# A change to a kernel

A Trainium2 kernel in Tile for eight cores. Each change is traced through the code before it is run; then its result is given, and at the end why.

## The inputs

From the reference program:

~~~python
kernel_name = 'mk_xattn_seq_d1_seqx_r4_edb9d5'
~~~

The reference program's inputs, by name, type and shape, before any split over the cores:

~~~text
x: bfloat16 [8, 256, 256]
ctx_1024: bfloat16 [8, 256, 256]
mask_BxSxS2_fk0: bfloat16 [8, 256, 256]
L0_xattn_Wq: bfloat16 [256, 256]
L0_xattn_bq: bfloat16 [256]
L0_xattn_Wk: bfloat16 [256, 256]
L0_xattn_bk: bfloat16 [256]
L0_xattn_Wv: bfloat16 [256, 256]
L0_xattn_bv: bfloat16 [256]
L0_xattn_Wo: bfloat16 [256, 256]
L0_xattn_bo: bfloat16 [256]
L0_xattn_Wg: bfloat16 [256, 256]
L0_xattn_bg: bfloat16 [256]
L0_xattn_W1: bfloat16 [1024, 256]
L0_xattn_b1: bfloat16 [1024]
L0_xattn_W2: bfloat16 [256, 1024]
L0_xattn_b2: bfloat16 [256]
L0_xattn_g1: bfloat16 [256]
L0_xattn_be1: bfloat16 [256]
L0_xattn_g2: bfloat16 [256]
L0_xattn_be2: bfloat16 [256]
~~~

## The kernel

This version passes the check below.

~~~python
from contextlib import ExitStack
import concourse.bass as bass
import concourse.tile as tile
from concourse import mybir
from concourse.masks import make_identity
from concourse.libnrt import CoreAddress, get_dma_mask_from_physical
from concourse.replica_groups import logical_to_physical_core_id
F32 = mybir.dt.float32
BF = mybir.dt.bfloat16
ACT = mybir.ActivationFunctionType
ALU = mybir.AluOpType
ENG = mybir.EngineType
PFX = "L0_xattn_"
GROUPS = [list(range(8))]
LOW, MIN_RC, MAX_RC = 1.0e-34, 1.0e-34, 1.0e33
SHIFT = -74.0
def mask_to_rank0(rank):
    return get_dma_mask_from_physical(logical_to_physical_core_id(rank, 0), logical_to_physical_core_id(0, 0))
def input_shard_spec():
    b = (("core_a", "core_b", "hbm"), None, None)
    return {"x": b, "ctx_1024": b, "mask_BxSxS2_fk0": b}
def kernel(tc, ins, outs):
    nc = tc.nc
    out = outs[0]
    W = {k: ins[PFX + k] for k in ("Wq", "bq", "Wk", "bk", "Wv", "bv", "Wo", "bo", "Wg", "bg", "W1", "b1", "W2", "b2", "g1", "be1", "g2", "be2")}
    with ExitStack() as st:
        cp = st.enter_context(tc.sbuf_pool(name="const", bufs=1))
        wk = st.enter_context(tc.sbuf_pool(name="work", bufs=2))
        pp = st.enter_context(tc.sbuf_pool(name="pexp", bufs=4))
        ps = st.enter_context(tc.psum_pool(name="ps", bufs=1))
        res = cp.tile([128, 2, 256], BF, name="res")
        with tc.manual_schedule(engines={ENG.Pool, ENG.PE, ENG.Activation, ENG.DVE}):
            last, good, redo = compute(nc, tc, ins, W, cp, wk, pp, ps, res)
        tc.hold_ready_signals(GROUPS, behind=last.ins)
        res2 = cp.tile([128, 2, 256], BF, name="res2")
        ok = nc.values_load(good[0:1, 0:1], min_val=0, max_val=1)
        with tc.If(ok < 1):
            redo(res2)
        fine = nc.values_load(good[0:1, 0:1], engines=(ENG.Pool, ENG.SP), min_val=0, max_val=1)
        with tc.If(fine < 1):
            nc.sync.dma_start(out=res[:], in_=res2[:])
        every = [cp.tile([128, 8, 256], BF, name=f"every{s}") for s in range(2)]
        n_inc = sum(bin(mask_to_rank0(r)).count("1") for r in range(1, 8))
        with tc.collective(replica_groups=GROUPS, shared_outs=[e[:] for e in every], sems=2) as cc:
            for arm in tc.SwitchCoreId([ENG.Pool, ENG.SP], n=512):
                rank = arm.logical % 8
                if rank == 0:
                    cc.wait_entry_barrier(synchronizes=[e[:] for e in every])
                    nc.sync.dma_start(out=out[0].rearrange("(s p) d -> p s d", p=128), in_=res[:])
                    for s in range(2):
                        cc.wait_inc(cc.sems[s], n_inc, acquire=[every[s][:]])
                        nc.sync.dma_start(out=out[1:8, s * 128:(s + 1) * 128, :].rearrange("b p d -> p b d"), in_=every[s][:, 1:8, :])
                else:
                    base = arm.logical - rank
                    tp = logical_to_physical_core_id(base, arm.node_id_4)
                    tgt = CoreAddress.from_physical(tp)
                    for s in range(2):
                        cc.remote_dma(every[s][:, rank, :], res[:, s, :], remote_sem=cc.sems[s], pid=tgt.pnc, routing_id=tgt.rid,
                                      dma_engine_mask=get_dma_mask_from_physical(arm.pa.phys, tp))
def compute(nc, tc, ins, W, cp, wk, pp, ps, res):
    V, A, P, T = nc.vector, nc.scalar, nc.gpsimd, nc.tensor
    mm = T.matmul
    x_sb = cp.tile([128, 2, 256], BF, name="x_sb")
    nc.sync.dma_start(out=x_sb[:, 0, :], in_=ins["x"][0, :128, :])
    A.dma_start(out=x_sb[:, 1, :], in_=ins["x"][0, 128:, :])
    m_sb = cp.tile([128, 2, 256], BF, name="m_sb")
    A.preload_act_table_set("natural_log_exp_and_others")
    A.dma_start(out=m_sb[:], in_=ins["mask_BxSxS2_fk0"][0].rearrange("(s p) t -> p s t", p=128))
    WT = {}
    for n, src, kk, oo in (("Wq", W["Wq"][:, :], 2, 256), ("Wk", W["Wk"][:, :], 2, 256), ("Wv", W["Wv"][:, :], 2, 256), ("Wo", W["Wo"][:, :], 2, 256),
                           ("ctx", ins["ctx_1024"][0], 2, 256), ("Wg", W["Wg"][:, :], 2, 256), ("W1", W["W1"][:, :], 2, 1024)):
        WT[n] = cp.tile([128, kk, oo], BF, name=n + "T")
        nc.sync.dma_start_transpose(out=WT[n][:], in_=src)
    count = [0]
    def bank(i, shape, dt, name):
        count[0] += 1
        return ps.tile(shape, dt, name=f"{name}_{count[0]}", offset=int(2048 * i))
    z = cp.tile([128, 128], BF, name="z")
    V.memset(z[:], 0.0)
    def keep_busy(*widths, b=0):
        wps = bank(b, [128, 4, 128], F32, "wps")
        for w in widths:
            mm(wps[:, :w, :], lhsT=z[:], rhs=z[:, None, :].to_broadcast([128, w, 128]), start=True, stop=True)
    keep_busy(4, 4, 4, 4, 4, 4, 2)
    iot = cp.tile([128, 8], mybir.dt.int32, name="iot")
    P.iota(iot[:], pattern=[[-16, 8]], base=0, channel_multiplier=1)
    par = [cp.tile([n, 128], BF, name=f"par{g}") for g, n in enumerate((4, 12, 128))]
    V.memset(par[2][:], 0.0)
    bt = cp.tile([128, 1792], BF, name="bt")
    V.memset(bt[:], 0.0)
    BO = {"bv": 0, "bo": 256, "b2": 512, "b1": 768}
    rows = {"g1": (0, 0), "be1": (0, 2), "bq": (2, 0), "g2": (1, 0), "be2": (1, 2), "b1": (1, 4)}
    def load_par(n):
        g, r = rows[n]
        P.dma_start(out=par[g][r:r + W[n].shape[0] // 128, :], in_=W[n][:].rearrange("(k p) -> k p", p=128))
    def load_bias(n):
        P.dma_start(out=bt[0:1, BO[n]:BO[n] + W[n].shape[0]], in_=W[n][:].rearrange("(o d) -> o d", o=1))
    for n in ("g1", "be1", "bq"):
        load_par(n)
    ident = cp.tile([128, 128], BF, name="ident")
    make_identity(nc, ident[:])
    va = cp.tile([128, 2, 16, 17], BF, name="va")
    low = cp.tile([128, 8, 17], BF, name="low")
    def pool_loads(names):
        for n in names:
            if n == "bg":
                P.dma_start(out=bt[1:2, 256:512], in_=W["bg"][:].rearrange("(o d) -> o d", o=1))
            elif n in rows:
                load_par(n)
            else:
                load_bias(n)
    def pool_constants():
        P.memset(va[:, :, :, 16:17], 1.0)
        P.memset(low[:], 0.0)
        P.memset(low[0:1, :, 16:17], LOW)
    pool_loads(("bv",))
    pm = cp.tile([128, 8], F32, name="pm")
    ge = cp.tile([128, 8], F32, name="ge")
    V.tensor_scalar(ge[:], iot[:], 0, None, op0=ALU.is_ge)
    V.tensor_scalar(pm[:], iot[:], 15, None, op0=ALU.is_le)
    V.tensor_tensor(pm[:], pm[:], ge[:], op=ALU.mult)
    par_eo = cp.tile([128, 2], F32, name="par_eo")
    V.tensor_reduce(par_eo[:], pm[:].rearrange("p (g e) -> p e g", e=2), axis=mybir.AxisListType.X, op=ALU.add)
    c_neg1e9 = cp.tile([128, 1], F32, name="c_neg1e9")
    V.memset(c_neg1e9[:], -1.0e9)
    c_eps = cp.tile([128, 1], F32, name="c_eps")
    V.memset(c_eps[:], 1e-5)
    ones = cp.tile([128, 128], BF, name="ones")
    V.memset(ones[:], 1.0)
    over = cp.tile([128, 1], BF, name="over")
    V.memset(over[:], -1.0 / 128)
    sel2 = cp.tile([128, 128], BF, name="sel2")
    def bias(ps, n):
        mm(ps, lhsT=sel2[:], rhs=bt[:, BO[n]:BO[n] + 256], start=True, stop=False)
    def biasT(ps, n, o, first):
        mm(ps, lhsT=bt[:, BO[n] + o:BO[n] + o + 128], rhs=sel2[:, :ps.shape[-1]], start=first, stop=False)
    mv = cp.tile([128, 2, 2], F32, name="mv1")
    st1 = cp.tile([128, 2, 6], F32, name="st1")
    rstd1 = cp.tile([128, 2, 1], F32, name="rstd1")
    def ln1_stats(s):
        V.bn_stats(st1[:, s, :], x_sb[:, s, :])
    def ln1_aggr(s):
        V.bn_aggr(mv[:, s, :], st1[:, s, :])
        A.activation(rstd1[:, s, :], mv[:, s, 1:2], ACT.Ln, bias=c_eps[:], scale=1.0)
    def ln1_exp(s):
        A.activation(rstd1[:, s, :], rstd1[:, s, :], ACT.Exp, scale=-0.5)
    mneg = cp.tile([128, 2, 256], BF, name="mneg")
    ln1_stats(0)
    V.tensor_scalar(sel2[:], iot[:, 0:1].to_broadcast([128, 128]), 1, None, op0=ALU.is_le)
    ln1_aggr(0)
    ln1_exp(0)
    ln1_stats(1)
    ln1_aggr(1)
    pool_loads(("bo", "bg", "g2", "be2", "b1"))
    for n in ("b1", "b2"):
        nc.sync.dma_start(out=bt[0:1, BO[n]:BO[n] + W[n].shape[0]], in_=W[n][:].rearrange("(o d) -> o d", o=1))
    WT["W2"] = cp.tile([128, 8, 256], BF, name="W2T")
    nc.sync.dma_start_transpose(out=WT["W2"][:], in_=W["W2"][:, :])
    pool_constants()
    wT = cp.tile([128, 2, 256], BF, name="wT")
    mq_ps = bank(4, [128, 516], BF, "mq_ps")
    mT_ps = mq_ps[:, 0:512].rearrange("p (q t s) -> p q t s", q=2, t=2)
    def turn_mask(q):
        for t in range(2):
            T.transpose(mT_ps[:, q, t, :], m_sb[:, q, t * 128:(t + 1) * 128], ident[:])
    prm = [cp.tile([128, n], F32, name=f"prm{g}") for g, n in enumerate((4, 12, 2))]
    pps = [None, None, None]
    def tr_prm(g):
        n = par[g].shape[0]
        if g == 2:
            pps[g] = bank(1, [128, 4], F32, "xs")[:]
            mm(pps[g][:, 2:4], lhsT=par[g][:], rhs=ident[:, 0:2], start=True, stop=True)
            return
        pps[g] = bank(5 - g, [128, n], BF, "pps")[:]
        T.transpose(pps[g], par[g][:], ident[:n, :n])
    def make_prm(g):
        if g == 0:
            A.activation(prm[g][:], pps[g], ACT.Identity)
        else:
            V.tensor_copy(prm[g][:], pps[g][:, 2:4] if g == 2 else pps[g])
    def col(n, i):
        g, r = rows[n]
        return prm[g][:, r + i:r + i + 1]
    tr_prm(0)
    keep_busy(3)
    make_prm(0)
    ln1_exp(1)
    seen = cp.tile([128, 4], F32, name="seen")
    A.activation(seen[:], prm[0][:], ACT.Identity)
    xh = cp.tile([128, 2, 256], BF, name="xh")
    psT = [[bank(6 - 4 * s + k, [128, 128], BF, "psT") for k in range(2)] for s in range(2)]
    xnT = cp.tile([128, 2, 256], BF, name="xnT")
    kT = cp.tile([128, 2, 256], BF, name="kT")
    qm = cp.tile([128, 2, 2, 256], BF, name="qm")
    def ln1(s):
        V.tensor_scalar(xh[:, s, :], x_sb[:, s, :], mv[:, s, 0:1], rstd1[:, s, :], op0=ALU.subtract, op1=ALU.mult)
    def ln1_turn(s):
        for k in range(2):
            T.transpose(psT[s][k][:], xh[:, s, k * 128:(k + 1) * 128], ident[:])
    def ln1_evac(s, k):
        if k == 0:
            A.activation(xnT[:, 0, s * 128:(s + 1) * 128], psT[s][0][:], ACT.Identity, bias=col("be1", 0), scale=col("g1", 0))
        else:
            V.tensor_scalar(xnT[:, 1, s * 128:(s + 1) * 128], psT[s][1][:], col("g1", 1), col("be1", 1), op0=ALU.mult, op1=ALU.add)
    def proj(o, n, m, ss=slice(0, 256)):
        for k in range(2):
            mm(o, lhsT=WT[n][:, k, m * 128:(m + 1) * 128], rhs=xnT[:, k, ss], start=(k == 0), stop=(k == 1))
    def proj_k(o, m, ss=slice(0, 256), start=True, stop=False):
        for k in range(2):
            mm(o, lhsT=WT["Wk"][:, k, m * 128:(m + 1) * 128], rhs=xnT[:, k, ss], start=start and k == 0, stop=stop and k == 1)
    def mean_off(o, m, start=False, stop=True):
        for k in range(2):
            mm(o, lhsT=WT["Wk"][:, k, m * 128:(m + 1) * 128], rhs=xm[:, k:k + 1].to_broadcast([128, o.shape[-1]]),
               start=start and k == 0, stop=stop and k == 1)
    xg = cp.tile([128, 2], F32, name="xg")
    xm = cp.tile([128, 2], BF, name="xm")
    ln1(0)
    ln1_turn(0)
    tr_prm(2)
    for k in range(2):
        mm(pps[2][:, k:k + 1], lhsT=xh[:, 0, k * 128:(k + 1) * 128], rhs=over[:], start=True, stop=True)
    turn_mask(0)
    ln1(1)
    ln1_turn(1)
    ln1_evac(0, 0)
    ln1_evac(0, 1)
    make_prm(2)
    V.tensor_tensor(xg[:], pps[2][:, 0:2], prm[0][:, 0:2], op=ALU.mult)
    V.tensor_tensor(xm[:], xg[:], prm[0][:, 2:4], op=ALU.subtract)
    ln1_evac(1, 0)
    ln1_evac(1, 1)
    q00 = bank(0, [128, 128], F32, "q")
    q1 = bank(7, [128, 256], F32, "q")
    k0 = [bank((5, 1)[t], [128, 128], F32, "k") for t in range(2)]
    kq = bank(6, [128, 384], F32, "kq")
    k1, q01 = kq[:, 0:256], kq[:, 256:384]
    proj(q00[:], "Wq", 0, slice(0, 128))
    def make_qm(m, q, s0, n):
        V.scalar_tensor_tensor(qm[:, m, :, s0:s0 + n], q[:, None, :].to_broadcast([128, 2, n]), col("bq", m),
                               par_eo[:, :, None].to_broadcast([128, 2, n]), op0=ALU.add, op1=ALU.mult)
    make_qm(0, q00[:], 0, 128)
    proj_k(k0[0][:], 0, slice(0, 128))
    mean_off(k0[0][:], 0)
    turn_mask(1)
    A.activation(kT[:, 0, 0:128], k0[0][:], ACT.Identity)
    A.activation(wT[:].rearrange("p t (q s) -> p q t s", q=2), mT_ps[:], ACT.Exp, bias=c_neg1e9[:], scale=1.0e9)
    proj_k(k0[1][:], 0, slice(128, 256))
    mean_off(k0[1][:], 0)
    proj(q1[:], "Wq", 1)
    vps = bank(7, [128, 2, 256], F32, "v_")
    def make_v(t):
        bias(vps[:, t, :], "bv")
        for k in range(2):
            mm(vps[:, t, :], lhsT=xnT[:, k, t * 128:(t + 1) * 128], rhs=WT["Wv"][:, k, :], start=False, stop=(k == 1))
    V.tensor_copy(kT[:, 0, 128:256], k0[1][:])
    make_qm(1, q1[:, 0:128], 0, 128)
    scs, pvs, pw = {}, {}, {}
    ON_PE = (3, 7)
    SPLIT = {7: (5, 7)}
    PAIR = (2, 4, 2, 5, 0, 2, 0)
    def scores(*pieces, ts=(0, 1)):
        for c, i in pieces:
            if 0 not in ts:
                continue
            scs.setdefault(c, [None, None])
            if c in SPLIT:
                scs[c][i] = bank(SPLIT[c][i], [128, 2, 2, 128], F32, "sc")[:]
            elif c == 0:
                if i == 0:
                    sc = [bank(2 - 2 * t, [128, 2, 512], F32, "sc") for t in range(2)]
                    scs[c] = [[sc[t][:, i, 0:256] for t in range(2)] for i in range(2)] + [sc]
            elif i == 0:
                sc = bank(PAIR[c], [128, 2, 2, 2, 128], F32, "sc")
                scs[c] = [sc[:, 0], sc[:, 1], sc]
        for t in ts:
            for c, i in pieces:
                s, m, r = c // 4, c % 4 // 2, 64 * (c % 2) + 32 * i
                mm(scs[c][i][t].rearrange("p (e s) -> p e s", e=2) if c == 0 else scs[c][i][:, t], lhsT=kT[r:r + 32, m, t * 128:(t + 1) * 128], rhs=qm[r:r + 32, m, :, s * 128:(s + 1) * 128],
                   start=c not in ON_PE or t == 0, stop=c not in ON_PE)
    def mask_on_pe(c, halves=(0, 1)):
        s = c // 4
        for i in halves:
            for t in range(2):
                mm(scs[c][i][:, t], lhsT=mneg[:, s, t * 128:(t + 1) * 128], rhs=ident[:, None, :].to_broadcast([128, 2, 128]),
                   start=False, stop=(t == 1))
    def fill(s, n):
        for _ in range(n):
            mm(X[s]["pr"][:], lhsT=z[:], rhs=x_sb[:, s, :], start=False, stop=False)
    def expo(c):
        pw[c] = pp.tile([128, 2, 4, 128], BF, name="p")
        if c == 0:
            for t in range(2):
                A.activation(pw[c][:, t].rearrange("p (i e) s -> p i (e s)", i=2), scs[c][2][t][:, :, 0:256], ACT.Exp, bias=SHIFT, scale=0.25)
        elif c in SPLIT:
            for i in range(2):
                A.activation(pw[c][:, :, 2 * i:2 * i + 2], scs[c][i], ACT.Exp, bias=SHIFT, scale=0.25)
        else:
            A.activation(pw[c][:].rearrange("p t (i e) s -> p i t (e s)", i=2), scs[c][2][:].rearrange("p i t e s -> p i t (e s)"),
                         ACT.Exp, bias=SHIFT, scale=0.25)
    masked = {}
    def mul(c, ts=slice(0, 2), eng=V, js=slice(0, 4)):
        if c not in masked:
            masked[c] = pp.tile([128, 2, 4, 128], BF, name="pw")
        w, s = masked[c], c // 4
        return eng.tensor_tensor(w[:, ts, js], pw[c][:, ts, js], wT[:, ts, None, s * 128:(s + 1) * 128].to_broadcast(
            [128, ts.stop - ts.start, js.stop - js.start, 128]), op=ALU.mult)
    def pv0(s, half):
        t = bank(((7, 6), (2, 0))[s][half], [128, 8, 17], F32, "pv")
        mm(t[:], lhsT=sel2[:], rhs=low[:], start=True, stop=False)
        pvs[s, half] = t[:]
    def pvm(c, js=range(4), ts=(0, 1), end=True):
        s, c4 = c // 4, c % 4
        p = masked.get(c, pw[c])
        for j in js:
            for t in ts:
                h = 4 * c4 + j
                last = end and j == 3 and t == 1 and c4 % 2 == 1
                mm(pvs[s, h // 8][:, h % 8, :], lhsT=p[:, t, j, :], rhs=va[:, t, h, :], start=False, stop=last)
    X = [{}, {}]
    def pre(s, half):
        ss = slice(s * 128, (s + 1) * 128)
        if half == 0:
            X[s]["pr"] = bank(4 - s, [128, 256], F32, "pr")
            bias(X[s]["pr"][:], "bo")
            mm(X[s]["pr"][:], lhsT=ident[:], rhs=x_sb[:, s, :], start=False, stop=False)
        else:
            for k in range(2):
                mm(X[s]["pr"][:], lhsT=WT["ctx"][:, k, ss], rhs=WT["Wg"][:, k, :], start=False, stop=False)
    def norm(s, halves=(0, 1), between=lambda: None):
        if 0 in halves:
            X[s]["o"] = wk.tile([128, 16, 16], BF, name="o")
            X[s]["rc"] = wk.tile([128, 16, 1], F32, name="rc")
        o, rc = X[s]["o"], X[s]["rc"]
        pieces = [(slice(8 * i, 8 * i + 8), pvs[s, i]) for i in halves]
        for hs, pv in pieces:
            V.reciprocal(rc[:, hs], pv[:, :, 16:17])
            between()
            V.tensor_tensor(o[:, hs], pv[:, :, 0:16], rc[:, hs].to_broadcast([128, hs.stop - hs.start, 16]), op=ALU.mult)
    def oT(s, ks=(0, 1)):
        if 0 in ks:
            X[s]["oT_ps"] = [None, None]
            X[s]["oT"] = wk.tile([128, 2, 128], BF, name="oT")
            if s == 0:
                X[s]["oT_both"] = bank(6, [128, 2, 128], BF, "oT_ps")
        of = X[s]["o"][:].rearrange("p h d -> p (h d)")
        for k in ks:
            X[s]["oT_ps"][k] = X[s]["oT_both"][:, k, :] if s == 0 else bank((2, 0)[k], [128, 128], BF, "oT_ps")[:]
            T.transpose(X[s]["oT_ps"][k], of[:, k * 128:(k + 1) * 128], ident[:])
    def oT_evac(s, ks=(0, 1)):
        if s == 0:
            V.tensor_copy(X[s]["oT"][:], X[s]["oT_both"][:])
            return
        for k in ks:
            if k == 0:
                A.activation(X[s]["oT"][:, k], X[s]["oT_ps"][k], ACT.Identity)
            else:
                V.tensor_copy(X[s]["oT"][:, k], X[s]["oT_ps"][k])
    def wo(s, ks=(0, 1)):
        for k in ks:
            mm(X[s]["pr"][:], lhsT=X[s]["oT"][:, k, :], rhs=WT["Wo"][:, k, :], start=False, stop=(k == 1))
    def stats(s):
        st6 = X[s]["st6"] = wk.tile([128, 6], F32, name="st6")
        V.bn_stats(st6[:], X[s]["pr"][:])
    def aggr(s):
        X[s]["mv"] = wk.tile([128, 2], F32, name="mv2")
        V.bn_aggr(X[s]["mv"][:], X[s]["st6"][:])
    def rstd(s):
        r = X[s]["rstd"] = wk.tile([128, 1], F32, name="rstd")
        A.activation(r[:], X[s]["mv"][:, 1:2], ACT.Ln, bias=c_eps[:], scale=1.0)
        A.activation(r[:], r[:], ACT.Exp, scale=-0.5)
    def center(s):
        t = X[s]["t2c"] = wk.tile([128, 256], BF, name="t2c")
        if s == 0:
            nm = wk.tile([128, 1], F32, name="nm")
            P.tensor_scalar(nm[:], X[s]["mv"][:, 0:1], -1.0, None, op0=ALU.mult)
            A.activation(t[:], X[s]["pr"][:], ACT.Identity, bias=nm[:], scale=1.0)
        else:
            for k in range(2):
                kc = slice(k * 128, (k + 1) * 128)
                V.tensor_scalar(t[:, kc], X[s]["pr"][:, kc], X[s]["mv"][:, 0:1], None, op0=ALU.subtract)
    def diag(s):
        d = X[s]["dg"] = wk.tile([128, 128], BF, name="dg")
        V.tensor_scalar(d[:], ident[:], X[s]["rstd"][:], None, op0=ALU.mult)
    def lT(s):
        X[s]["lT_ps"] = [None, None]
        for k in range(2):
            X[s]["lT_ps"][k] = bank((7, 5)[k], [128, 128], F32, "lT")[:]
            mm(X[s]["lT_ps"][k], lhsT=X[s]["t2c"][:, k * 128:(k + 1) * 128], rhs=X[s]["dg"][:], start=True, stop=True)
    def lT_evac(s):
        l = X[s]["lT"] = [wk.tile([128, 128], BF, name=f"lTs{k}") for k in range(2)]
        A.activation(l[0][:], X[s]["lT_ps"][0], ACT.Identity, bias=col("be2", 0), scale=col("g2", 0))
        V.tensor_scalar(l[1][:], X[s]["lT_ps"][1], col("g2", 1), col("be2", 1), op0=ALU.mult, op1=ALU.add)
    PIECES = [(b, range(2 * i, 2 * i + 2)) for i, b in enumerate((6, 1, 2, 0))], [(b, range(f, f + 1)) for f, b in enumerate((6, 1, 2, 0, 7, 5, 6, 1))]
    def hidden(s, i):
        if i == 0:
            X[s]["hp"], X[s]["hT"] = {}, {}
        b, fs = PIECES[s][i]
        X[s]["hp"][i] = bank(b, [128, len(fs), 128], F32, "hp")[:]
        X[s]["hT"][i] = wk.tile([128, len(fs), 128], BF, name=f"hT{s}_{i}")
    def ffn1_bias(s, i):
        hidden(s, i)
        for j, f in enumerate(PIECES[s][i][1]):
            biasT(X[s]["hp"][i][:, j, :], "b1", f * 128, j == 0)
    def ffn1(s, i, ks=(0, 1)):
        if s == 1:
            hidden(s, i)
        fs = PIECES[s][i][1]
        for j, f in enumerate(fs):
            for k in ks:
                mm(X[s]["hp"][i][:, j, :], lhsT=WT["W1"][:, k, f * 128:(f + 1) * 128], rhs=X[s]["lT"][k][:],
                   start=(s == 1 and k == 0), stop=(k == 1 and f == fs[-1]))
    def relu(s, i, on_act):
        h, t = X[s]["hp"][i], X[s]["hT"][i]
        b1 = col("b1", i)
        if s == 0 and on_act:
            A.activation(t[:], h, ACT.Relu)
        elif s == 0:
            V.tensor_scalar(t[:], h, 0.0, None, op0=ALU.max)
        elif on_act:
            A.activation(t[:, 0, :], h[:, 0, :], ACT.Relu, bias=b1, scale=1.0)
        else:
            V.tensor_scalar(t[:, 0, :], h[:, 0, :], b1, 0.0, op0=ALU.add, op1=ALU.max)
    def ffn2_bias(s):
        mm(X[s]["pr"][:], lhsT=sel2[:], rhs=bt[:, BO["b2"]:BO["b2"] + 256], start=False, stop=False, skip_group_check=True)
    def ffn2(s, i, last=False):
        for j, f in enumerate(PIECES[s][i][1]):
            mm(X[s]["pr"][:], lhsT=X[s]["hT"][i][:, j, :], rhs=WT["W2"][:, f, :], start=False,
               stop=(last and f == PIECES[s][i][1][-1]), skip_group_check=True)
    def final(s, res=res):
        A.activation(res[:, s, :], X[s]["pr"][:], ACT.Identity)
    off = cp.tile([128, 2, 16], BF, name="off")
    good = cp.tile([1, 1], mybir.dt.int32, name="good")
    def check(s):
        r = X[s]["rc"][:].rearrange("p h o -> p (h o)")
        c = wk.tile([128, 16], F32, name="clamped")
        P.tensor_scalar(c[:], r, MIN_RC, MAX_RC, op0=ALU.max, op1=ALU.min)
        return P.tensor_tensor(off[:, s, :], c[:], r, op=ALU.subtract)
    def verdict():
        n = bank(5, [128, 32], F32, "n")
        mm(n[:], lhsT=ones[:], rhs=off[:].rearrange("p s h -> p (s h)"), start=True, stop=True)
        tot = wk.tile([1, 1], F32, name="tot")
        def decide():
            V.tensor_reduce(tot[:], n[0:1, :], axis=mybir.AxisListType.X, op=ALU.add)
            P.tensor_scalar(good[:], tot[:], 0.0, None, op0=ALU.is_equal)
        return decide
    def redo(res2):
        bk = wk.tile([2, 128], BF, name="bk")
        nc.sync.dma_start(out=bk[:], in_=W["bk"][:].rearrange("(k p) -> k p", p=128))
        bps = bank(0, [128, 2], BF, "bps")
        T.transpose(bps[:], bk[:], ident[:2, :2])
        bkc = wk.tile([128, 2], F32, name="bkc")
        V.tensor_copy(bkc[:], bps[:])
        kf = wk.tile([128, 2, 256], BF, name="kf")
        for m in range(2):
            k_ = bank(1 + m, [128, 256], F32, "kf")
            for k in range(2):
                mm(k_[:], lhsT=WT["Wk"][:, k, m * 128:(m + 1) * 128], rhs=xnT[:, k, :], start=(k == 0), stop=(k == 1))
            V.tensor_scalar(kf[:, m, :], k_[:], bkc[:, m:m + 1], None, op0=ALU.add)
        for s in range(2):
            pv = bank(7, [128, 16, 17], F32, "pv")
            pvs[s, 0], pvs[s, 1] = pv[:, 0:8], pv[:, 8:16]
            for c in range(4):
                sc = bank(2 * (c % 2), [128, 4, 256], F32, "scx")
                for j in range(4):
                    h = 4 * c + j
                    mm(sc[:, j, :], lhsT=qm[h % 8 // 2 * 32:h % 8 // 2 * 32 + 32, h // 8, h % 2, s * 128:(s + 1) * 128],
                       rhs=kf[h % 8 // 2 * 32:h % 8 // 2 * 32 + 32, h // 8, :], start=(j % 2 == 0), stop=False)
                for j in range(4):
                    mm(sc[:, j, :], lhsT=ident[:], rhs=mneg[:, s, :], start=False, stop=(j % 2 == 1))
                nmax = wk.tile([128, 4], F32, name="nmax")
                V.tensor_reduce(nmax[:], sc[:], axis=mybir.AxisListType.X, op=ALU.max)
                V.tensor_scalar(nmax[:], nmax[:], -0.25, None, op0=ALU.mult)
                p = wk.tile([128, 4, 256], BF, name="pf")
                pT_ps = bank(4 + c % 2, [128, 2, 4, 128], BF, "pT")
                for j in range(4):
                    A.activation(p[:, j, :], sc[:, j, :], ACT.Exp, bias=nmax[:, j:j + 1], scale=0.25)
                    for t in range(2):
                        T.transpose(pT_ps[:, t, j, :], p[:, j, t * 128:(t + 1) * 128], ident[:])
                pw[0] = wk.tile([128, 2, 4, 128], BF, name="pTs")
                V.tensor_copy(pw[0][:], pT_ps[:])
                for j in range(4):
                    h = 4 * c + j
                    for t in range(2):
                        mm(pv[:, h, :], lhsT=pw[0][:, t, j, :], rhs=va[:, t, h, :], start=(h == 0 and t == 0), stop=(h == 15 and t == 1))
            rest(s, res2)
    def rest(s, res2):
        X[s] = {}
        norm(s)
        pre(s, 0)
        pre(s, 1)
        oT(s)
        oT_evac(s)
        wo(s)
        stats(s)
        aggr(s)
        rstd(s)
        center(s)
        diag(s)
        lT(s)
        lT_evac(s)
        for i in range(len(PIECES[s])):
            if s == 0:
                ffn1_bias(s, i)
            ffn1(s, i)
            relu(s, i, True)
        ffn2_bias(s)
        for i in range(len(PIECES[s])):
            ffn2(s, i, i == len(PIECES[s]) - 1)
        final(s, res2)
    T0, T1 = slice(0, 1), slice(1, 2)
    scores((0, 0), (0, 1), ts=(0,))
    proj_k(k1, 1)
    scores((0, 0), (0, 1), ts=(1,))
    scores((1, 0), (1, 1))
    expo(0)
    expo(1)
    mean_off(k1, 1)
    proj(q01, "Wq", 0, slice(128, 256))
    V.tensor_copy(kT[:, 1, :], k1)
    make_qm(0, q01, 128, 128)
    make_qm(1, q1[:, 128:256], 128, 128)
    make_v(0)
    make_v(1)
    scores((2, 0), (2, 1), (3, 0), (3, 1))
    expo(2)
    mul(0, T1, P)
    mul(0, T0)
    tr_prm(1)
    make_prm(1)
    V.tensor_scalar(mneg[:], m_sb[:], -1.0, 4.0e9, op0=ALU.add, op1=ALU.mult)
    V.tensor_copy(va[:, :, :, 0:16], vps[:].rearrange("p t (h d) -> p t h d", d=16))
    mask_on_pe(3)
    expo(3)
    pre(0, 0)
    mul(1)
    scores((4, 0), (4, 1))
    expo(4)
    pv0(0, 0)
    pvm(0)
    pvm(1)
    mul(2)
    norm(0, (0,))
    scores((5, 0), (5, 1))
    expo(5)
    pv0(0, 1)
    pvm(2)
    pvm(3)
    norm(0, (1,))
    pre(0, 1)
    mul(4, T1, P)
    mul(4, T0)
    scores((6, 0), (6, 1), (7, 0), (7, 1))
    expo(6)
    oT(0)
    oT_evac(0)
    mask_on_pe(7)
    expo(7)
    wo(0)
    mul(5)
    stats(0)
    mul(6, T1, P, slice(2, 4))
    mul(6, T0)
    aggr(0)
    mul(6, T1, V, slice(0, 2))
    pv0(1, 0)
    pvm(4)
    pre(1, 0)
    pvm(5)
    ffn1_bias(0, 0)
    pv0(1, 1)
    pvm(6, ts=(0,))
    pvm(7, (0, 1))
    pvm(6, ts=(1,))
    rstd(0)
    center(0)
    check(0)
    norm(1, (0,))
    pvm(7, (2, 3))
    pre(1, 1)
    oT(1, (0,))
    oT_evac(1, (0,))
    norm(1, (1,), between=lambda: diag(0))
    last = check(1)
    ffn1_bias(0, 1)
    lT(0)
    oT(1, (1,))
    oT_evac(1, (1,))
    lT_evac(0)
    ffn1_bias(0, 2)
    ffn2_bias(0)
    wo(1)
    ffn1(0, 0, (0,))
    ffn1(0, 1, (0,))
    decide = verdict()
    stats(1)
    aggr(1)
    decide()
    ffn1(0, 0, (1,))
    relu(0, 0, True)
    rstd(1)
    ffn1(0, 1, (1,))
    center(1)
    relu(0, 1, True)
    ffn1_bias(0, 3)
    ffn1(0, 2)
    diag(1)
    relu(0, 2, False)
    ffn1(0, 3)
    relu(0, 3, True)
    ffn2(0, 0)
    ffn2_bias(1)
    lT(1)
    lT_evac(1)
    ffn2(0, 1)
    ffn2(0, 3)
    ffn2(0, 2, True)
    final(0)
    for i in range(8):
        ffn1(1, i)
        relu(1, i, i % 2 == 1)
    for i in range(8):
        ffn2(1, i, i == 7)
    final(1)
    return last, good, redo
~~~

## The check

Each version is built for the chip and then run in the instruction-level simulator with its race detector on. The run must end, and the outputs must be finite and agree with the reference within bounds. A version can fail by a data race, a semaphore race, a deadlock, NaN or inf, wrong values, a read of memory that it has not written, or a refusal by the build. The simulator fills memory that was never written with NaN and refuses most reads of bytes that still belong to an earlier tile. Tile gives a tile its slot at its first write; tiles of one tag take their slots in the order in which the code first writes them, while other ready work may be reordered; a deadlock over slots is found when the kernel is built.

## Change 1, to the kernel above

~~~diff
--- before.py
+++ after.py
@@ -253,7 +253,8 @@
         for k in range(2):
             mm(vps[:, t, :], lhsT=xnT[:, k, t * 128:(t + 1) * 128], rhs=WT["Wv"][:, k, :], start=False, stop=(k == 1))
     V.tensor_copy(kT[:, 0, 128:256], k0[1][:])
-    make_qm(1, q1[:, 0:128], 0, 128)
+    make_qm(1, q1[:], 0, 256)
+    V.tensor_scalar(mneg[:], m_sb[:], -1.0, 4.0e9, op0=ALU.add, op1=ALU.mult)
     scs, pvs, pw = {}, {}, {}
     ON_PE = (3, 7)
     SPLIT = {7: (5, 7)}
@@ -515,24 +516,23 @@
     expo(0)
     expo(1)
     mean_off(k1, 1)
-    proj(q01, "Wq", 0, slice(128, 256))
     V.tensor_copy(kT[:, 1, :], k1)
-    make_qm(0, q01, 128, 128)
-    make_qm(1, q1[:, 128:256], 128, 128)
     make_v(0)
     make_v(1)
     scores((2, 0), (2, 1), (3, 0), (3, 1))
     expo(2)
     mul(0, T1, P)
     mul(0, T0)
+    proj(q01, "Wq", 0, slice(128, 256))
+    make_qm(0, q01, 128, 128)
     tr_prm(1)
     make_prm(1)
-    V.tensor_scalar(mneg[:], m_sb[:], -1.0, 4.0e9, op0=ALU.add, op1=ALU.mult)
     V.tensor_copy(va[:, :, :, 0:16], vps[:].rearrange("p t (h d) -> p t h d", d=16))
     mask_on_pe(3)
     expo(3)
     pre(0, 0)
-    mul(1)
+    mul(1, T1, P)
+    mul(1, T0)
     scores((4, 0), (4, 1))
     expo(4)
     pv0(0, 0)
~~~

### Trace

1. The diff, hunk by hunk.
 - Hunk 1: `make_qm(1, q1[:, 0:128], 0, 128)` becomes `make_qm(1, q1[:], 0, 256)`, reading all of bank 7's `q1` and writing `qm[:, 1, :, 0:256]`. The `mneg` tensor_scalar moves up here (DVE, SBUF to SBUF).
 - Hunk 2a: `proj(q01, ...)` and `make_qm(0, q01, 128, 128)` move from before `make_v` to after `mul(0, T0)`. The second `make_qm(1, ...)` goes.
 - Hunk 2b: the old `mneg` line is removed.
 - Hunk 2c: `mul(1)` becomes `mul(1, T1, P)` and `mul(1, T0)`.

2. Shapes of the wider `make_qm`. `q` is [128, 256]; `q[:, None, :].to_broadcast([128, 2, 256])` matches `qm[:, 1, :, 0:256]`, [128, 2, 256]. `par_eo` broadcasts to the same shape. One tensor input is in PSUM (`q1`), the other, `par_eo`, is in SBUF, and the scalar is `col("bq", 1)` = `prm[0][:, 3:4]`, made by `make_prm(0)`. All legal on DVE.

3. Is `q1` complete at that point? `proj(q1[:], "Wq", 1)` uses the default `ss` 0:256, and `xnT` is fully written by `ln1_evac(1, 1)` earlier. Both halves are valid. The next tile in bank 7 is `vps`, first written by `make_v(0)`, which follows the last `q1` read in both versions. The release is earlier now, so bank 7 is clear.

4. `mneg` early: does it have its source? `m_sb` is loaded by DMA at the top, and `turn_mask` already reads it on PE. `mneg` was allocated before `ln1_stats(0)`. Its readers are `mask_on_pe(3)`, `mask_on_pe(7)` and `redo`, all later. Nobody writes it twice. Closed.

5. Bank 6: `kq` is [128, 384] F32, 1536 bytes. `k1` takes columns 0:256 and `q01` 256:384. Who next opens bank 6? `scores` uses PAIR: c=1 at bank 4 (two banks, 4 and 5), c=2 at 2–3, c=3 at 5–6, because PAIR[3] = 5 and the tile [128,2,2,2,128] F32 is 4096 bytes. So `scores((3,0),(3,1))` writes bank 6.
 In the new order that call stands before `proj(q01, ...)`, which writes `kq`, the earlier tile of bank 6.

6. Does the tile at offset 2048·5 of 4096 bytes overlap `kq`? It covers bytes 10240 to 14336; `kq` starts at 12288 and ends at 13824. Half `sc[:, 1]`, written by piece (3,1), is exactly bank 6. In the old code `q01` was written and read before `scores((3, ...))`, so `kq` was finished by then. Now the program writes and reads `kq` after the new tile took the same bytes.

7. What does each layer do with it? Tile gives the score tile its slot at its first write, and that write must wait for the release of `kq`. The release depends on all accessors of `kq`, including the later `make_qm(0, q01, 128, 128)` read.
 The block is under `manual_schedule` for Pool, PE, Activation and DVE, so PE keeps code order: `scores(3)` first, then `proj(q01)`. `scores(3)` waits for the `kq` release; that needs `proj(q01)`, which stands behind it on PE. This is a cycle.

8. Could the bytes merely be overwritten instead? If the allocation did not wait, `proj(q01)` would start with `start=True` in bank 6, clearing the bank's written bits and writing columns 256:384 inside `sc[:, 1]`. The c=3 group still has `mask_on_pe(3)` to accumulate with `start=False`, so its partial scores would be overwritten or an earlier tile's bytes refused. That reading gives F or G, but the slot rule in the task's statement has deadlocks over slots found at the build.

9. Does something else rescue the order? `scores(2)` at banks 2–3 and `qm[:, 0, :, 128:256]` concern only later s=1 pieces: c=4 is the first reader of that part (s=1, m=0), after the new `make_qm`. So the data dependence of q01 is fine; only the bank is not.

10. `mul(1, T1, P)`: `masked[1]` is allocated with tag `pw` at the Pool write; inputs `pw[1]` and `wT` are SBUF, so Pool is allowed. The `pexp` pool has four bufs per tag, and order of first writes is 0, 1, 2 as before. The two halves are disjoint slices, and `pvm(1)` waits for both. Closed.

11. Weighing: every changed place closes except `q01`. Its tile `kq` is still to be written and read after `scores((3, 1))` must take bank 6, with PE order fixed. The forecast is a slot deadlock found at the build, with a refused or clobbered access the lesser alternative.

Verdict before the run: it deadlocks (chance of passing: 4 in 100).

### Result

The version deadlocked.

~~~text
concourse.bass_interp.DeadlockException: Deadlock detected!
Tile sc_20_296 (needed by I-299, InstMatmult from kernel.py::279) is waiting for a slot of tag 'offset=10240 bytes=4096 bufs=1 align_bytes=32' of pool 'ps' (bufs=1); live tiles on the bytes of that tag's free slots: kq_14_244.
If tiles on the same bytes must be live at the same time, give one of them other bytes, for example with offset= or a larger ring window.
Core 0, ins I-300, InstMatmult from kernel.py::279 deadlocked waiting for instruction I-299, InstMatmult from kernel.py::279 to start in instruction I-300
Core 0, ins I-301, InstMatmult from kernel.py::279 deadlocked waiting for instruction I-300, InstMatmult from kernel.py::279 to start in instruction I-301
Core 0, ins I-306, InstActivation from kernel.py::299 deadlocked waiting for instruction I-302, InstMatmult from kernels/tile_ow
~~~

## Trying a fix

Step 7 found it. `sc_20_296` is the c=3 tile, 4096 bytes from 2048·5 = 10240; `kq_14_244` holds `q01`. I-299, its first write, waits for that tile's release. Moving `scores` for c=3 behind `make_qm(0, q01, 128, 128)` breaks the cycle and keeps the late projection.

~~~diff
--- before.py
+++ after.py
@@ -520,5 +520,5 @@
     make_v(0)
     make_v(1)
-    scores((2, 0), (2, 1), (3, 0), (3, 1))
+    scores((2, 0), (2, 1))
     expo(2)
     mul(0, T1, P)
@@ -526,4 +526,5 @@
     proj(q01, "Wq", 0, slice(128, 256))
     make_qm(0, q01, 128, 128)
+    scores((3, 0), (3, 1))
     tr_prm(1)
     make_prm(1)
~~~

The last access to `kq` now precedes the first write of the c=3 tile. The new wait runs through `make_qm` and `mul(0, T0)` on DVE to `expo(0)` and the exponential of `wT`, none of which needs c=3. Scores for c=3 still precede `mask_on_pe(3)` and `expo(3)`, and no tile is added. The remaining risk is a second fault hidden behind the deadlock, perhaps in the Pool half of `mul(1)`; it looks small. Chance of passing: 93 in 100.

The patched version passed the check.

The run confirms that the build finds no slot cycle and the outputs agree; no chip ran the patched version. The patch cures the fault and keeps the late `q01` lines. It gives up issuing the c=3 scores together with those of c=2: they waited for the DVE read by `make_qm(0, q01, 128, 128)` in the passing kernel too, but that read now stands behind `mul(0, T0)` on DVE. Moving both `q01` lines ahead of all these scores would also mend it, but takes that hunk back. No run tested the other hunks alone.

## Why change 1 failed

The rule, which the message bears out, is that a tile's first write waits until the live tiles on its bytes are released, and a release needs every access to the whole tile, a slice read late included. `tc.manual_schedule` keeps the code order on PE, so a matmul behind the waiting one cannot serve that release.

In the passing kernel the same sharing was safe because both `q01` lines preceded the scores of c=3.

On a chip. The build stops while the instructions are being ordered, so no program exists and nothing reaches a chip.

The trace in hindsight. The forecast was right, and by the true cause: steps 5 to 7 decide it, and they hold.

Step 2 is false: "`col("bq", 1)` = `prm[0][:, 3:4]`, made by `make_prm(0)`". With `"bq": (2, 0)` it is `prm[2][:, 1:2]`, made by `make_prm(2)`, still earlier.

Step 9 is false where "`scores(2)` at banks 2–3" is said to "concern only later s=1 pieces": c=2 has s = 2 // 4 = 0 and reads the `qm` of m=1, columns 0:128.

The message settles the doubt of step 8: the allocation does wait, so no overwriting comes about. The patched version passed with the early `mneg`, the wider `make_qm` and the split `mul(1)` in it, which agrees with steps 3, 4 and 10.

To carry over. When a write or read of one slice of a PSUM tile moves later under `manual_schedule`, list every tile that takes any of the whole tile's bytes (multi-bank tiles included) and look at each one first written, in code order, between this tile's own first write and a moved line. That first write must not stand ahead of the moved line on its engine, and the moved line must not depend on it through other engines.
